# A change to a kernel

A Trainium2 kernel in raw Bass. Each change is traced through the code before it is run; then its result is given, and at the end why.

## The inputs

The reference program's inputs, by name, type and shape:

~~~text
x: float32 [4096, 256]
adj: float32 [4096, 4096]
L0_gnn_W: float32 [256, 256]
L0_gnn_b: float32 [256]
L1_gnn_W_sa: float32 [256, 256]
L1_gnn_a_sa: float32 [1, 512]
L1_gnn_W_gcnb: float32 [256, 256]
L1_gnn_b_gcnb: float32 [256]
L1_gnn_Wa: float32 [1, 512]
L1_gnn_ba: float32 [1]
L1_gnn_Wb: float32 [1, 512]
L1_gnn_bb: float32 [1]
~~~

## The kernel

This version passes the check below. Parts that the changes do not touch are left out, as marked.

~~~python
from contextlib import ExitStack
import numpy as np
import concourse.bass as bass
from concourse import mybir
ALU = mybir.AluOpType
ACT = mybir.ActivationFunctionType
AX = mybir.AxisListType.X
F32, F16, F8 = mybir.dt.float32, mybir.dt.float16, mybir.dt.float8e4
U8, U32 = mybir.dt.uint8, mybir.dt.uint32
RMAX = bass.bass_isa.ReduceOp.max
RADD = bass.bass_isa.ReduceOp.add
P = 128
N = 4096
D = 256
T = N // P
KD = D // P
PW = 256
NPAN = N // PW
NQ = NPAN // 2
PT = 4
SJ = 2
GS = T // SJ
NSTRIP = NQ * GS
RING = 6
SLOTS = 3
ZACT = 12
ZLAG = 12
OUTER = 16
LATE = 4
WTS = 13
WTS_AT = 6
WARM = 20
CH = 8
NCH = T // CH
NP = T // 2
YC = D + 1
GC = D + 2
HC = D + 1
NEX = 4
ROW = 272
WG = GC + NEX
WC = WG + D
EPS = 1e-5
F16_TOP = 32768.0
KAPPA = 16384.0
MU = 16384.0
X1S = 1024.0
PROJ = X1S * D ** 0.5
GSC = 0.5 / PROJ
PROD = ("M3", "M4", "M1", "M6", "M2", "M5", "M7")
NPROD = len(PROD)
NDIFF = 5
H1, H2 = slice(0, P), slice(P + 2, D + 2)
SLOPE = 0.01
EDGE, NONE = 8, 128
EDGE_VAL = 2.0 ** -6
XCUT = (0, 2, 4, 8, 16, 24, 32)
X1RING = 4
ER = 4
BASE = 16512
O_X = 0
O_Z = O_X + T * 2 * ROW * 2
O_Y = O_Z + T * 2 * ROW * 2
O_C = O_Y + T * 2 * ROW * 2
O_S = O_C + SLOTS * 2 * T * PW
O_L1 = O_S + 4 * CH * PW * 4
O_PERS = O_L1 + 16384
TOP = 229344 - BASE
class Steps:
    def __init__(self, eng, sem):
        self.eng, self.sem, self.n, self.base = eng, sem, 0, 0
    def then(self, ins):
        ins.then_inc(self.sem, 1)
        self.n += 1
    def sync(self):
        self.eng.wait_ge(self.sem, self.n + self.base)
def build(nc, x, adj, W0, b0, Wsa, asa, Wg, bg, Wa, ba, Wb, bb, out):
    def at(name, shape, dt, off):
        size = int(np.prod(shape[1:])) * mybir.dt.size(dt)
        assert off + size <= TOP, (name, off + size, TOP)
        return nc.alloc_sbuf_tensor_at(name, shape, dt, offset=BASE + off)
    class Area:
        def __init__(self, off, end):
            self.off, self.end = off, end
        def __call__(self, name, shape, dt):
            t = at(name, shape, dt, self.off)
            self.off += -(-int(np.prod(shape[1:])) * mybir.dt.size(dt) // 32) * 32
            assert self.off <= self.end, (name, self.off, self.end)
            return t
# ... lines 90 to 124 left out
    ta = area("ta", [P, T], F32)
    tb = area("tb", [P, T], F32)
    rr = area("rr", [P, T], F32)
    epsr = area("epsr", [P, T], F32)
    rab = area("rab", [P, T, 2], F32)
# ... lines 130 to 152 left out
    XM, BAB = column(len(XCUT) - 1), column(2)
    XMX, XALL, XG, SX, K64 = (column() for _ in range(5))
    TMP, WMX, WN, AL, IAL, WS = (column() for _ in range(6))
    HINVA, EXS, QSC, QB = (column() for _ in range(4))
    NM, NMAX, WZ, MH = (column() for _ in range(4))
    MH2 = column(2)
    BN, MV, VE, RS, DEG, REC = (
# ... lines 160 to 165 left out
    a8d = nc.dram_tensor("a8_scratch", [NPAN, P, T, PW], U8)
    x1d = nc.dram_tensor("x1_scratch", [N, D], F32)
    sld = nc.dram_tensor("sl_scratch", [N], F32)
    sl0d = nc.dram_tensor("sl0_scratch", [2 * PW], F32)
    hd = nc.dram_tensor("h_scratch", [P, T, 2 * ROW], F16)
    with ExitStack() as ctx:
        ps = ctx.enter_context(nc.psum_tensor("ps", [P, 8, 512], F32))
        block_sem = lambda name: ctx.enter_context(nc.semaphore(name))
        S = {}
        for name in (
# ... lines 176 to 181 left out
            "q_ready", "qa_ready", "hhi_ready", "hlo_ready", "nsr_ready",
            "nsr_max", "nmt_done", "nmax_ready", "arg_ready", "rr_ready", "sl_ready", "slt_done", "slrow_ready", "sl_out",
            "sl0_out", "ex_ready", "alpha_ready", "slb_ready", "masked", "exp_done", "ehigh_ready", "elow_ready",
            "diff_ready", "prod_done", "low_m34", "low_m1", "low_m52", "low_m67", "mid_read", "m52_read", "m67_read",
            "comb_ready", "ext_ready", "bias_ready", "echunk_done", "tile_done", "epsr_ready",
            "gates_ready", "tanh_ready", "gated_ready", "attend_done",
# ... lines 188 to 196 left out
        XTP = lambda t: ps[:, 4 + t % 2, 0:D]
        ZP = lambda t: ps[:, 6 + t % 2, 0:D]
        ACC = lambda n: ps[:, n % PT, 0:YC]
        U = lambda n: ps[:, n % PT, 0:D]
        BG = lambda n: ps[:, 4 + n % 2, 0:WG]
        BH, BT = ps[:, 6, 0:D], ps[:, 7, 0:D]
        FIRST_52 = (4, 7)
        PH = lambda b: ps[:, 4 + b, :]
# ... lines 205 to 208 left out
        def casts_until(s):
            mine = sum(on_act(i) for i in range(s + 1))
            return mine, s + 1 - mine
        def z_is_copied(eng, t):
            eng.wait_ge(*((S["zf_act"], t + 1) if t < ZACT else (S["zf_dve"], t + 1 - ZACT)))
        def g_sums(eng, p):
            eng.wait_ge(S["g_ready"], 2 * p + 2)
            eng.tensor_tensor(gb[:, 2, :], gb[:, 0, :], gb[:, 1, :], ALU.add)
            eng.tensor_tensor(fs[:, 0, :], gb[:, 0, H1], gb[:, 1, H2], ALU.subtract)
            eng.tensor_tensor(fs[:, 1:3, :], gb[:, 0:2, H1], gb[:, 0:2, H2], ALU.add).then_inc(S["gsum_ready"], 1)
        def h_place(n):
            return hst[:, n % 2] if n < T - 2 else fb[:, n]
        def differences(slot, op, p0, p1):
            a = pan[:, slot, 2 * p0:2 * p1, :].bitcast(U32).rearrange("p (q two) c -> p q (two c)", two=2)
            o = dd[:, p0:p1, 6 * P * 2:8 * ROW].bitcast(U32)
            part = lambda v, i: v[:, :, i * (P // 4):(i + 1) * (P // 4)]
            x11, x21, x12, x22 = range(4)
            plus, minus = ((x11, x22), (x21, x22), (x21, x11), (x12, x11), (x12, x22))[op]
            return part(o, op), part(a, plus), part(a, minus)
        DIFF_ORDER = (0, 2, 1, 3, 4)
        def gate(eng, sem, value, passed):
            eng.wait_ge(sem, value)
            eng.sem_inc(S[passed], 1)
        block = ctx.enter_context(nc.Block())
        @block.sync
        def _(sp):
# ... lines 235 to 248 left out
            def codes_when_cast(qq):
                for sem, n in zip(("cast_act", "cast_dve"), casts_until(qq * GS + GS - 1)):
                    sp.wait_ge(S[sem], n)
                for h in range(2):
                    sp.dma_start(a8d[2 * qq + h], codes[:, qq % SLOTS, h]).then_inc(codes_out[qq % SLOTS], 16)
# ... lines 254 to 258 left out
            for s in range(NSTRIP):
# ... lines 260 to 263 left out
                sp.dma_start(strip[:, s % RING], adj_view[:, g * SJ:(g + 1) * SJ, qq * 2 * PW:(qq + 1) * 2 * PW]
                             ).then_inc(strip_in[s % RING], 16)
                if s == WTS_AT:
                    load_weights()
                if s >= RING and (s - RING) % GS == GS - 1:
                    codes_when_cast((s - RING) // GS)
            last = (NQ - 3) % SLOTS
# ... lines 271 to 300 left out
            def sp_panel(s, m):
                gate(sp, S["masked"], s * NCH + NCH, "passed_sp")
                gate(sp, S["prod_done"], s * NPROD + NPROD, "passed_sp")
                sp.dma_start(pan[:, m], a8d[s + 2]).then_inc(panel_in[m], 16)
                sp.dma_start(slb[:, m, :], sld[bass.ds(s * PW + 2 * PW, PW)].partition_broadcast(P)
                             ).then_inc(slb_in[m], 16)
            def sp_rows(s):
                gate(sp, S["out_ready"], s + 1, "passed_sp")
                sp.dma_start(rows_of(out, bass.ds(s * PW, PW)), ot[:]).then_inc(out_sent, 16)
                gate(sp, S["x1r_used"], s + 1, "passed_sp")
                sp.dma_start(x1r[:], rows_of(x1d, bass.ds(s * PW + PW, PW))).then_inc(x1r_in, 16)
# ... lines 312 to 324 left out
        def _(pool):
# ... lines 326 to 339 left out
            def z_with_bias(n):
                if n >= 2:
                    pool.wait_ge(S["r_ready"], n - 1)
                z_is_copied(pool, n)
                pool.tensor_tensor(zb[:, n % 2, :], zf[:, n, 0:D], b0b[:], ALU.add).then_inc(S["zb_ready"], 1)
            for n in range(2):
                z_with_bias(n)
            for n in range(T):
# ... lines 348 to 352 left out
                if n == 3:
                    g_sums(pool, 0)
                if n >= 4 and n % 2 == 0:
                    g_sums(pool, (n - 2) // 2)
            def pool_bias(s):
                gate(pool, S["comb_ready"], s + 1, "passed_pool")
                pool.tensor_tensor(w[:], w[:], bgb[:].unsqueeze(1).broadcast_to([P, 2, D]), ALU.add
                                   ).then_inc(S["bias_ready"], 1)
            def pool_rstd(s):
                gate(pool, S["ystat_ready"], s + 1, "passed_pool")
                pool.tensor_tensor(sc1[:, RS2], sc1[:, VE2], sc[:, MH2], ALU.pow).then_inc(S["yrstd_ready"], 1)
                gate(pool, S["yrstd_ready"], s + 1, "passed_pool")
                for e in range(2):
                    c = SH2.start + e
                    p_ = pool.tensor_scalar(sc1[:, c:c + 1], sc1[:, RS2.start + e:RS2.start + e + 1],
                                            two(MV2, 2)[:, e, 0:1], -1.0, ALU.mult, ALU.mult)
                p_.then_inc(S["yshift_ready"], 1)
# ... lines 370 to 380 left out
        def cast_waits(eng, s):
            qq = s // GS
            eng.wait_ge(strip_in[s % RING], 16 * (s // RING + 1))
            if qq >= SLOTS:
                eng.wait_ge(S["acc_done"], PT * (qq - SLOTS + 1))
                eng.wait_ge(codes_out[qq % SLOTS], 32 * (qq // SLOTS))
        def codes_of(s):
            return codes[:, s // GS % SLOTS, :, s % GS * SJ:(s % GS + 1) * SJ, :].rearrange("p h j i -> p j h i")
        strip_of = lambda s: strip[:, s % RING].rearrange("p j (h i) -> p j h i", i=PW)
        def split_at(t):
            upto = lambda i: 0 if i < ZACT else min(i - 1, 3 * (i - ZACT) // 2 + 2)
            return range(upto(t - 1), T if t == T else upto(t))
        ACT_CASTS = [s for s in range(NSTRIP) if on_act(s)]
        DVE_CASTS = [s for s in range(NSTRIP) if not on_act(s)]
        @block.scalar
        def _(act):
            todo = iter(ACT_CASTS)
            def cast(count):
                for s in [next(todo) for _ in range(count)]:
                    cast_waits(act, s)
                    act.activation(codes_of(s), strip_of(s), ACT.Copy, scale=float(EDGE - NONE),
                                   bias=float(NONE)).then_inc(S["cast_act"], 1)
            def xt_copy(t):
                act.wait_ge(S["xt_done"], t + 1)
                if t >= 2:
                    act.wait_ge(S["z_done"], t - 1)
                act.copy(xt[:, t % 2, :], XTP(t)).then_inc(S["xt_ready"], 1)
            def z_copy(t):
                act.wait_ge(S["z_done"], t + 1)
                act.copy(zf[:, t, 0:D], ZP(t)).then_inc(S["zf_act"], 1)
            def y_hi(t):
                z_is_copied(act, t)
                if t == 0:
                    act.wait_ge(S["sx_ready"], 1)
                act.activation(y[:, t, 0, 0:D], zf[:, t, 0:D], ACT.Copy, scale=sc[:, SX]).then_inc(S["yhi_ready"], 1)
            for t in range(T):
                xt_copy(t)
                if 1 <= t <= ZACT:
                    z_copy(t - 1)
                for i in split_at(t):
                    y_hi(i)
                if t == ZACT - 1 or t > ZACT and t % 3 != 0:
                    cast(1)
            for t in split_at(T):
                y_hi(t)
            def x1t_copy(n):
                t = n
                act.wait_ge(S["x1t_done"], n + 1)
                if n >= 2:
                    act.wait_ge(S["proj_done"], n - 1)
                act.activation(x1t[:, n % 2, 0, :], BT, ACT.Copy, scale=X1S).then_inc(S["x1t_ready"], 1)
                act.wait_ge(S["x1_ready"], n + 1)
                act.dma_start(x1d[t * P:(t + 1) * P, :], x1[:, n % X1RING, :]).then_inc(x1_out[n % X1RING], 16)
            def proj_copies(n):
                t, p = n, n // 2
                if 0 < n < T - 1:
                    act.wait_ge(S["hlo_ready"], n)
                    act.dma_start(hd[:, n - 1, :], hst[:, (n - 1) % 2].rearrange("p k c -> p (k c)")
                                  ).then_inc(h_out[(n - 1) % 2], 16)
                act.wait_ge(S["proj_done"], n + 1)
                if n == 0:
                    act.wait_ge(S["alpha_ready"], 1)
                act.activation(q[:, t:t + 1], BG(n)[:, GC + 3:WG], ACT.Exp, scale=sc[:, QSC], bias=sc[:, QB]
                               ).then_inc(S["q_ready"], 1)
                act.activation(ex[:, t, :], BG(n)[:, GC:WG], ACT.Copy, scale=sc[:, EXS]).then_inc(S["ex_ready"], 1)
                if n % 2 == 0 and p >= 1:
                    act.wait_ge(S["gsum_ready"], p)
                    act.wait_ge(S["forms_ready"], p)
                act.activation(gb[:, n % 2, :], BG(n)[:, 0:GC], ACT.Copy, scale=GSC).then_inc(S["g_ready"], 1)
                act.wait_ge(S["q_ready"], n + 1)
                act.activation(qa[:, t:t + 1], q[:, t:t + 1], ACT.Copy, scale=1.0 / PROJ).then_inc(S["qa_ready"], 1)
                act.wait_ge(S["qa_ready"], n + 1)
                h = h_place(n)
                if 2 <= n < T - 2:
                    act.wait_ge(h_out[n % 2], 16 * (n // 2))
                act.activation(h[:, 0, D:HC], q[:, t:t + 1], ACT.Copy, scale=KAPPA)
                act.activation(h[:, 0, 0:D], BH, ACT.Copy, scale=qa[:, t:t + 1]).then_inc(S["hhi_ready"], 1)
            def forms_hi(p):
                act.wait_ge(S["gsum_ready"], p + 1)
                act.activation(fa4[:, p, 0:2, 0:P + 2], gb[:, 0:3:2, 0:P + 2], ACT.Copy)
                act.activation(fa4[:, p, 2:4, 0:P + 2], gb[:, 1:3, P:GC], ACT.Copy)
                act.activation(zz[:, p, 0:3 * D].rearrange("p (a b) -> p a b", b=D)[:, :, 0:P], fs[:], ACT.Copy
                               ).then_inc(S["ghi_ready"], 1)
            cast(1)
            x1t_copy(0)
            cast(1)
            proj_copies(0)
            x1t_copy(1)
            cast(1)
            proj_copies(1)
            x1t_copy(2)
            forms_hi(0)
            cast(1)
            proj_copies(2)
            x1t_copy(3)
            cast(1)
            proj_copies(3)
            cast(1)
            for n in range(PT + 2, T + 3):
                if n > PT + 2:
                    proj_copies(n - 3)
                more = n // PT + 1 < NQ and n < T
                if n - 2 < T:
                    x1t_copy(n - 2)
                if n % 2 == 0:
                    forms_hi((n - 3) // 2)
                if more:
                    cast(2)
            assert next(todo, None) is None
            def exp_chunk(s, slot, c, nth=0, first=False, behind={}):
                if not first:
                    gate(act, S["elow_ready"], s * NCH + c + 1 - ER, "passed_act")
                    if c == 0:
                        gate(act, slb_in[slot], nth * 16, "passed_act")
                for jj in range(CH):
                    jb = c * CH + jj
                    if jj in behind:
                        behind[jj](0)
                    e_ = act.activation(ec[:, c % ER, jj, :], slb[:, slot, :], ACT.Exp, scale=-(1 - SLOPE),
                                        bias=nsb[:, jb:jb + 1])
                e_.then_inc(S["exp_done"], 1)
            def high_chunk(s, c, first=False):
                if not first:
                    gate(act, S["echunk_done"], s * NCH + c + 1 - NCH, "passed_act")
                gate(act, S["masked"], s * NCH + c + 1, "passed_act")
                act.activation(em[:, c, 0], ec[:, c % ER], ACT.Copy, scale=MU / EDGE_VAL
                               ).then_inc(S["ehigh_ready"], 1)
            def gates(s, m):
                gate(act, S["ext_ready"], s + 1, "passed_act")
                for e in range(2):
                    for c in range(2):
                        act.activation(two(TH, 2)[:, c, e:e + 1], two(EXT, 2)[:, e, c:c + 1], ACT.Tanh,
                                       scale=sc[:, HINVA], bias=rab[:, bass.ds(s * 2 + e, 1), c]
                                       ).then_inc(S["tanh_ready"], 1)
                gate(act, S["tanh_ready"], s * 4 + 4, "passed_act")
                act.activation(sc1[:, ATT[m]], sc1[:, TH], ACT.Copy, scale=0.5, bias=0.5).then_inc(S["gates_ready"], 1)
            def gated(s, m, first=False):
                gate(act, S["gates_ready"], s + 1, "passed_act")
                gate(act, S["bias_ready"], s + 1, "passed_act")
                if not first:
                    gate(act, S["attend_done"], s, "passed_act")
                for e in range(2):
                    a_ = act.activation(wb[:, e, :], w[:, e, :], ACT.Copy, scale=two(ATT[m], 2)[:, 1, e:e + 1])
                a_.then_inc(S["gated_ready"], 1)
            def sigmoid(s):
                gate(act, S["attend_done"], s + 1, "passed_act")
                act.activation(sg[:], sg[:], ACT.Tanh, scale=sc[:, HINVA]).then_inc(S["sigmoid_ready"], 1)
            def norm(s, first=False):
                gate(act, S["yshift_ready"], s + 1, "passed_act")
                if not first:
                    gate(act, out_sent, s * 16, "passed_act")
                for e in range(2):
                    c, b = RS2.start + e, SH2.start + e
                    a_ = act.activation(ot[:, e, :], sg[:, e, :], ACT.Identity, scale=sc1[:, c:c + 1],
                                        bias=sc1[:, b:b + 1])
                a_.then_inc(S["out_ready"], 1)
            def low_m34(u):
                gate(act, S["prod_done"], u * NPROD + 2, "passed_act")
                act.copy(lc[:, 0:2, :], ps[:, 0:2, P + 2:2 * P + 4]).then_inc(S["low_m34"], 1)
            def low_m1(u):
                gate(act, S["prod_done"], u * NPROD + 3, "passed_act")
                act.copy(lc[:, 2, 0:P], ps[:, 2, P:2 * P]).then_inc(S["low_m1"], 1)
            def low_m52(u, first=False):
                gate(act, S["prod_done"], u * NPROD + 6, "passed_act")
                gate(act, S["mid_read"], u * 2 + 1, "passed_act")
                if first:
                    for i, bank in enumerate(FIRST_52):
                        a_ = act.copy(lc[:, i, :], ps[:, bank, P + 2:2 * P + 4])
                else:
                    a_ = act.copy(lc[:, 0:2, :], ps[:, 0:2, P + 2:2 * P + 4])
                a_.then_inc(S["low_m52"], 1)
            def low_m67(u, first=False):
                gate(act, S["prod_done"], u * NPROD + NPROD + first, "passed_act")
                gate(act, S["mid_read"], u * 2 + 2, "passed_act")
                act.copy(lc[:, 2:4, 0:P], ps[:, 2:4, P:2 * P]).then_inc(S["low_m67"], 1)
            def act_step(s, m, nth, ramp=False, second=False):
                n = 1 - m
                exp_chunk(s + 1, n, 0, nth)
                high_chunk(s, 2)
                if not ramp:
                    norm(s - 2, second)
                    low_m52(s)
                high_chunk(s, 3)
                if not ramp:
                    low_m67(s)
                gates(s, m)
                exp_chunk(s + 1, n, 1)
                if ramp:
                    low_m34(s + 1)
                high_chunk(s + 1, 0)
                exp_chunk(s + 1, n, 2)
                if not ramp:
                    low_m34(s + 1)
                exp_chunk(s + 1, n, 3)
                high_chunk(s + 1, 1)
                sigmoid(s - 1)
                gated(s, m)
                low_m1(s + 1)
            for sem, n in zip(("cast_act", "cast_dve"), casts_until(NSTRIP - 1)):
                act.wait_ge(S[sem], n)
            act.wait_ge(S["slb_ready"], 2)
            exp_chunk(0, 0, 0, first=True, behind={4: low_m34, 5: low_m1, 7: lambda u: low_m52(u, first=True)})
            exp_chunk(0, 0, 1, first=True, behind={6: lambda u: low_m67(u, first=True)})
            act.wait_ge(S["acc_done"], T)
            for j in range(SLOTS):
                act.wait_ge(codes_out[j], 32 * len(range(j, NQ, SLOTS)))
            high_chunk(0, 0, True)
            act.wait_ge(S["m52_read"], 1)
            low_m34(1)
            act.wait_ge(S["arg_ready"], 1)
            act.activation(rr[:], tb[:], ACT.Exp).then_inc(S["rr_ready"], 1)
            high_chunk(0, 1, True)
            exp_chunk(0, 0, 2, first=True)
            low_m1(1)
            for j in range(X1RING):
                act.wait_ge(x1_out[j], 16 * T // X1RING)
            act.wait_ge(S["proj_done"], T)
            exp_chunk(0, 0, 3, first=True)
            gates(0, 0)
            gated(0, 0, first=True)
            high_chunk(0, 2, True)
            high_chunk(0, 3, True)
            low_m52(1)
            exp_chunk(1, 1, 0, 1)
            exp_chunk(1, 1, 1)
            high_chunk(1, 0)
            low_m67(1)
            exp_chunk(1, 1, 2)
            high_chunk(1, 1)
            exp_chunk(1, 1, 3)
            act_step(1, 1, 2, ramp=True)
            act_step(2, 0, 2, second=True)
            with act.Fori(1, NPAN // 2 - 1) as k:
                act_step(k * 2 + 1, 1, k + 2)
                act_step(k * 2 + 2, 0, k + 2)
            high_chunk(NPAN - 1, 2)
            norm(NPAN - 3)
            low_m52(NPAN - 1)
            high_chunk(NPAN - 1, 3)
            low_m67(NPAN - 1)
            gates(NPAN - 1, 1)
            sigmoid(NPAN - 2)
            gated(NPAN - 1, 1)
            norm(NPAN - 2)
            for e in range(2):
                act.wait_ge(S["attend_done"], NPAN + e)
                act.activation(sg[:, e, :], sg[:, e, :], ACT.Tanh, scale=sc[:, HINVA]).then_inc(S["sigmoid_ready"], 1)
        @block.vector
        def _(dve):
            st = Steps(dve, S["dve_step"])
            todo = iter(DVE_CASTS)
            dve.memset(sc[:, MH], -0.5)
            dve.memset(sc[:, MH2], -0.5)
            dve.memset(y[:, :, 0, D:YC], 1.0)
            dve.memset(y[:, :, 1, D:YC], 0.0).then_inc(S["const_ready"], 1)
            def cast(count):
                for s in [next(todo) for _ in range(count)]:
                    cast_waits(dve, s)
                    dve.tensor_scalar(codes_of(s), strip_of(s), float(EDGE - NONE), float(NONE),
                                      ALU.mult, ALU.add).then_inc(S["cast_dve"], 1)
            def x_max(c):
                t0, t1 = XCUT[c], XCUT[c + 1]
                dve.wait_ge(x_in[c], 16)
                st.then(dve.tensor_reduce(sc[:, c:c + 1], xs[:, t0:t1, 0:D], mybir.AxisListType.XY, ALU.max,
                                          apply_absolute_value=True))
            def z_copy(t):
                dve.wait_ge(S["z_done"], t + 1)
                dve.tensor_copy(zf[:, t, 0:D], ZP(t)).then_inc(S["zf_dve"], 1)
            def z_bound():
                dve.wait_ge(S["w0_in"], 16)
                st.then(dve.scalar_tensor_tensor(out=wabs[:], in0=w0[:], scalar=-1.0, in1=w0[:], op0=ALU.mult,
                                                 op1=ALU.max))
                st.sync()
                dve.tensor_tensor(wabs[:, 0, :], wabs[:, 0, :], wabs[:, 1, :], ALU.add).then_inc(S["wabs_ready"], 1)
# ... lines 655 to 666 left out
            def y_lo(t):
                dve.wait_ge(S["yhi_ready"], t + 1)
                dve.scalar_tensor_tensor(out=y[:, t, 1, 0:D], in0=zf[:, t, 0:D], scalar=sc[:, SX],
                                         in1=y[:, t, 0, 0:D], op0=ALU.mult, op1=ALU.subtract
                                         ).then_inc(S["ylo_ready"], 1)
            def weight_column(k, c):
                dve.wait_ge(S["wts_in"], 16 * (WTS - 1))
                st.then(dve.scalar_tensor_tensor(out=wsum[:, 0:D], in0=wp[:, k, WG:WC], scalar=1.0,
                                                 in1=asab[:, c * D:(c + 1) * D], op0=ALU.mult, op1=ALU.mult,
                                                 accum_out=wp[:, k, GC + 2 + c:GC + 3 + c]))
                st.sync()
            def weight_squares():
                flat = lambda a: a.rearrange("p k c -> p (k c)")
                st.then(dve.tensor_tensor(flat(wsq[:]), flat(wp[:]), flat(wp[:]), ALU.mult))
                st.sync()
                dve.tensor_tensor(wsq[:, 1, :], wsq[:, 0, :], wsq[:, 1, :], ALU.add).then_inc(S["wsq_ready"], 1)
            def weight_norm():
                dve.wait_ge(S["wsum_ready"], 1)
                st.then(dve.tensor_reduce(sc[:, TMP], wsum[:], AX, ALU.max))
                st.sync()
                dve.tensor_scalar(sc[:, WMX], sc[:, TMP], 1e-30, None, ALU.max).then_inc(S["wnorm_ready"], 1)
            def weight_scale():
                dve.wait_ge(S["alpha_pow"], 1)
                st.then(dve.tensor_scalar(sc[:, AL], sc[:, WN], F16_TOP / D ** 0.5, None, ALU.mult))
                st.sync()
                st.then(dve.reciprocal(sc[:, IAL], sc[:, AL]))
                st.sync()
                st.then(dve.tensor_scalar(sc[:, HINVA], sc[:, IAL], 1.0 / EDGE_VAL, None, ALU.mult))
                st.then(dve.tensor_scalar(bgb[:], bgb[:], sc[:, AL], 0.5 * EDGE_VAL, ALU.mult, ALU.mult))
                dve.memset(hst[:, :, :, HC:ROW], 0.0)
                st.then(dve.tensor_scalar(sc[:, EXS], sc[:, IAL], 1.0 / PROJ, None, ALU.mult))
                st.then(dve.tensor_scalar(sc[:, QSC], sc[:, IAL], -SLOPE / PROJ, None, ALU.mult))
                st.then(dve.tensor_scalar(sc[:, WS], sc[:, AL], D ** 0.5, None, ALU.mult))
                dve.tensor_scalar(sc[:, QB], sc[:, IAL], -SLOPE * F16_TOP, None, ALU.mult).then_inc(S["alpha_ready"], 1)
            def weight_parts(part):
                st.sync()
                if part == 0:
                    st.then(dve.tensor_scalar(wps[:, :, 0, :], wp[:], sc[:, WS], None, ALU.mult))
                else:
                    dve.scalar_tensor_tensor(out=wps[:, :, 1, :], in0=wp[:], scalar=sc[:, WS], in1=wps[:, :, 0, :],
                                             op0=ALU.mult, op1=ALU.subtract).then_inc(S["wps_ready"], 1)
            z_bound()
            for c in range(len(XCUT) - 1):
                x_max(c)
            st.sync()
            dve.tensor_reduce(sc[:, XMX], sc[:, XM], AX, ALU.max).then_inc(S["xmax_part"], 1)
            z_scale()
            for t in range(ZACT, T):
                z_copy(t)
                for i in split_at(t):
                    y_lo(i)
                if t % 3 != 1:
                    cast(1)
                if 22 <= t < 26:
                    weight_column((t - 22) // 2, t % 2)
                if t == 26:
                    weight_squares()
                if t == 30:
                    weight_norm()
            for t in split_at(T):
                y_lo(t)
            def forms_lo(p):
                dve.wait_ge(S["ghi_ready"], p + 1)
                dve.tensor_tensor(fa4[:, p, 0:2, P + 2:2 * P + 4], gb[:, 0:3:2, 0:P + 2], fa4[:, p, 0:2, 0:P + 2],
                                  ALU.subtract)
                dve.tensor_tensor(fa4[:, p, 2:4, P + 2:2 * P + 4], gb[:, 1:3, P:GC], fa4[:, p, 2:4, 0:P + 2],
                                  ALU.subtract)
                z = zz[:, p, 0:3 * D].rearrange("p (a b) -> p a b", b=D)
                dve.tensor_tensor(z[:, :, P:D], fs[:], z[:, :, 0:P], ALU.subtract).then_inc(S["forms_ready"], 1)
            def h_lo(n):
                t, h = n, h_place(n)
                dve.wait_ge(S["hhi_ready"], n + 1)
                dve.scalar_tensor_tensor(out=h[:, 1, D:HC], in0=q[:, t:t + 1], scalar=KAPPA, in1=h[:, 0, D:HC],
                                         op0=ALU.mult, op1=ALU.subtract)
                dve.scalar_tensor_tensor(out=h[:, 1, 0:D], in0=BH, scalar=qa[:, t:t + 1],
                                         in1=h[:, 0, 0:D], op0=ALU.mult, op1=ALU.subtract
                                         ).then_inc(S["hlo_ready"], 1)
            def difference(slot, op, p0=0, p1=NP):
                o, a, b = differences(slot, op, p0, p1)
                return dve.scalar_tensor_tensor(out=o, in0=b, scalar=0x7f7f7f7f, in1=a, op0=ALU.bitwise_and,
                                                op1=ALU.bitwise_xor)
            def x1t_lo(n):
                dve.wait_ge(S["x1t_ready"], n + 1)
                dve.scalar_tensor_tensor(out=x1t[:, n % 2, 1, :], in0=BT, scalar=X1S,
                                         in1=x1t[:, n % 2, 0, :], op0=ALU.mult, op1=ALU.subtract
                                         ).then_inc(S["x1t_lo_ready"], 1)
            def degree(n):
                ln = lnst[:, n % 2, :]
                dve.wait_ge(S["acc_done"], n + 1)
                if n >= 2:
                    dve.wait_ge(S["x1_ready"], n - 1)
                st.then(dve.tensor_scalar(ln[:, DEG], ps[:, n % PT, D:YC], 1.0 / EDGE_VAL, 1.0, ALU.mult, ALU.max))
                st.then(dve.scalar_tensor_tensor(out=U(n), in0=U(n), scalar=sc[:, K64], in1=zf[:, n, 0:D],
                                                 op0=ALU.mult, op1=ALU.add))
                st.sync()
                st.then(dve.reciprocal(ln[:, REC], ln[:, DEG]))
            def residual(n):
                ln = lnst[:, n % 2, :]
                st.sync()
                dve.wait_ge(S["zb_ready"], n + 1)
                dve.scalar_tensor_tensor(out=U(n), in0=U(n), scalar=ln[:, REC], in1=zb[:, n % 2, :], op0=ALU.mult,
                                         op1=ALU.add).then_inc(S["r_ready"], 1)
                if n >= X1RING:
                    dve.wait_ge(x1_out[n % X1RING], 16 * (n // X1RING))
                    dve.wait_ge(S["x1t_done"], n - X1RING + 1)
                dve.wait_ge(S["r_ready"], n + 1)
                st.then(dve.scalar_tensor_tensor(out=x1[:, n % X1RING, :], in0=U(n), scalar=0.0,
                                                 in1=xs[:, n, 0:D], op0=ALU.max, op1=ALU.add))
            def stats(n):
                ln = lnst[:, n % 2, :]
                st.sync()
                st.then(dve.bn_stats(ln[:, BN], x1[:, n % X1RING, :]))
                st.sync()
                st.then(dve.bn_aggr(ln[:, MV], ln[:, BN]))
                st.sync()
                dve.tensor_scalar(ln[:, VE], ln[:, 7:8], EPS, None, ALU.add).then_inc(S["stat_ready"], 1)
            def normalize(n):
                ln = lnst[:, n % 2, :]
                dve.wait_ge(S["rstd_ready"], n + 1)
                dve.tensor_scalar(x1[:, n % X1RING, :], x1[:, n % X1RING, :], ln[:, 6:7], ln[:, RS], ALU.subtract,
                                  ALU.mult).then_inc(S["x1_ready"], 1)
            def head(n):
                degree(n)
                residual(n)
                stats(n)
            weight_scale()
            for part in range(2):
                weight_parts(part)
            head(0)
            cast(1)
            normalize(0)
            head(1)
            x1t_lo(0)
            normalize(1)
            cast(1)
            head(2)
            h_lo(0)
            normalize(2)
            x1t_lo(1)
            cast(1)
            head(3)
            h_lo(1)
            x1t_lo(2)
            normalize(3)
            forms_lo(0)
            cast(1)
            h_lo(2)
            x1t_lo(3)
            cast(2)
            head(4)
            h_lo(3)
            normalize(4)
            cast(1)
            for n in range(PT + 2, T + 3):
                more = n // PT + 1 < NQ and n < T
                if n - 1 < T:
                    degree(n - 1)
                if n == T + 2:
                    dve.wait_ge(S["ex_ready"], T)
                    dve.tensor_scalar(nsr[:], ex[:, :, 3], -1.0, None, ALU.mult).then_inc(S["nsr_ready"], 1)
                    dve.wait_ge(S["nsr_ready"], 1)
                    dve.tensor_reduce(sc[:, NM], nsr[:], AX, ALU.max).then_inc(S["nsr_max"], 1)
                    dve.tensor_copy(slc[:], ex[:, :, 2]).then_inc(S["sl_ready"], 1)
                if PT + 2 < n < T + 2:
                    h_lo(n - 3)
                if n - 1 < T:
                    residual(n - 1)
                if n - 2 < T:
                    x1t_lo(n - 2)
                if n - 1 < T:
                    stats(n - 1)
                if n % 2 == 0 and n < T + 2:
                    forms_lo((n - 3) // 2)
                if more:
                    cast(1)
                if n - 1 < T:
                    normalize(n - 1)
                if more:
                    cast(1)
                if T - 2 <= n <= T:
                    if n == T - 2:
                        dve.wait_ge(panel_in[0], 16)
                    for op in (DIFF_ORDER[0:2], DIFF_ORDER[2:4], DIFF_ORDER[4:])[n - T + 2]:
                        difference(0, op, 0, NP - 2).then_inc(S["diff_ready"], 1)
            assert next(todo, None) is None
            g_sums(dve, NP - 1)
            dve.tensor_scalar(nsb[:], ex[:, :, 3], -(1 - SLOPE), None, ALU.mult).then_inc(S["slb_ready"], 1)
            dve.wait_ge(S["nmt_done"], 1)
            dve.tensor_reduce(sc[:, NMAX], ps[:, 5, P:2 * P], AX, ALU.max).then_inc(S["nmax_ready"], 1)
            for m in range(2):
# ... lines 857 to 859 left out
            forms_lo(NP - 1)
            for op in DIFF_ORDER:
                difference(0, op, NP - 2, NP).then_inc(S["diff_ready"], 1)
            def row_ends():
                h_lo(T - 1)
                dve.wait_ge(S["slt_done"], 1)
                dve.tensor_scalar(slrow[:], ps[0:T, 5, 0:P], sc[0:T, NMAX], None, ALU.min
                                  ).then_inc(S["slrow_ready"], 1)
            def row_factors():
                for c in range(2):
                    st.then(dve.tensor_scalar(rab[:, :, c], ex[:, :, c], sc[:, BAB.start + c:BAB.start + c + 1], 0.5,
                                              ALU.add, ALU.mult))
                dve.wait_ge(S["sl_ready"], 1)
                st.then(dve.tensor_scalar(ta[:], slc[:], sc[:, NMAX], None, ALU.subtract))
                st.then(dve.tensor_scalar(tb[:], slc[:], SLOPE, sc[:, QB], ALU.mult, ALU.add))
                st.sync()
                st.then(dve.tensor_scalar(ta[:], ta[:], 0.0, 1 - SLOPE, ALU.max, ALU.mult))
                st.sync()
                dve.tensor_tensor(tb[:], tb[:], ta[:], ALU.add).then_inc(S["arg_ready"], 1)
            def denominators():
                dve.wait_ge(S["rr_ready"], 1)
                dve.tensor_scalar(epsr[:], rr[:], EPS * MU * KAPPA, 1e-30, ALU.mult, ALU.max
                                  ).then_inc(S["epsr_ready"], 1)
            def mask_chunk(s, slot, c):
                gate(dve, S["exp_done"], s * NCH + c + 1, "passed_dve")
                dve.scalar_tensor_tensor(out=ec[:, c % ER], in0=ec[:, c % ER], scalar=1.0,
                                         in1=pan[:, slot, c * CH:(c + 1) * CH, :].bitcast(F8), op0=ALU.min,
                                         op1=ALU.mult).then_inc(S["masked"], 1)
            def low_chunk(s, c):
                gate(dve, S["ehigh_ready"], s * NCH + c + 1, "passed_dve")
                dve.scalar_tensor_tensor(out=em[:, c, 1], in0=ec[:, c % ER], scalar=MU / EDGE_VAL, in1=em[:, c, 0],
                                         op0=ALU.mult, op1=ALU.subtract).then_inc(S["elow_ready"], 1)
            def some_differences(u, slot, ops, done=NPROD):
                gate(dve, S["prod_done"], (u - 1) * NPROD + done, "passed_dve")
                for op in ops:
                    difference(slot, op).then_inc(S["diff_ready"], 1)
            def middle(u):
                gate(dve, S["low_m34"], u + 1, "passed_dve")
                dve.tensor_tensor(m34[:], ps[:, 0:2, 0:P + 2], lc[:, 0:2, :], ALU.add).then_inc(S["mid_read"], 1)
                gate(dve, S["mid_read"], u * 2 + 1, "passed_dve")
                st.then(dve.tensor_tensor(t134[:], halves(m34)[:, 0, :], halves(m34)[:, 1, :], ALU.add))
            def middle_m1(u):
                gate(dve, S["low_m1"], u + 1, "passed_dve")
                st.sync()
                st.then(dve.tensor_tensor(t134[:], lc[:, 2, 0:P], t134[:], ALU.add))
                st.sync()
                dve.tensor_tensor(t134[:], ps[:, 2, 0:P], t134[:], ALU.add).then_inc(S["mid_read"], 1)
            def read_52(u, first=False):
                gate(dve, S["low_m52"], u + 1, "passed_dve")
                if first:
                    for i, bank in enumerate(FIRST_52):
                        s_ = dve.tensor_tensor(s52[:, i, :], ps[:, bank, 0:P + 2], lc[:, i, :], ALU.add)
                else:
                    s_ = dve.tensor_tensor(s52[:], ps[:, 0:2, 0:P + 2], lc[:, 0:2, :], ALU.add)
                s_.then_inc(S["m52_read"], 1)
            def add_52(u, first=False):
                wq = w[:].rearrange("p e (h c) -> p (e h) c", c=P)
                if not first:
                    gate(dve, S["gated_ready"], u, "passed_dve")
                gate(dve, S["m52_read"], u + 1, "passed_dve")
                for e, c in ((0, 0), (1, P)):
                    e_ = dve.tensor_tensor(two(EXT, 2)[:, e, :], s52[:, e, c:c + 2], m34[:, e, c:c + 2], ALU.add)
                e_.then_inc(S["ext_ready"], 1)
                st.then(dve.tensor_tensor(wq[:, 1:3, :], halves(s52), halves(m34), ALU.add))
            def sums_52(u):
                read_52(u)
                add_52(u)
            def read_67(u):
                gate(dve, S["low_m67"], u + 1, "passed_dve")
                dve.tensor_tensor(s67[:], ps[:, 2:4, 0:P], lc[:, 2:4, 0:P], ALU.add).then_inc(S["m67_read"], 1)
            def add_67(u):
                wq = w[:].rearrange("p e (h c) -> p (e h) c", c=P)
                gate(dve, S["m67_read"], u + 1, "passed_dve")
                st.then(dve.tensor_tensor(s67[:], s67[:], t134[:].unsqueeze(1).broadcast_to([P, 2, P]), ALU.add))
                st.sync()
                dve.tensor_tensor(wq[:, 0:4:3, :], s67[:], wq[:, 1:3, :], ALU.subtract).then_inc(S["comb_ready"], 1)
            def sums_67(u):
                read_67(u)
                add_67(u)
            def attend(s, m, first=False):
                tiles = bass.ds(s * 2, 2)
                h = ps[:, 4 + 2 * m:6 + 2 * m, :]
                gate(dve, S["echunk_done"], s * NCH + NCH, "passed_dve")
                if first:
                    dve.wait_ge(S["epsr_ready"], 1)
                st.then(dve.tensor_tensor(sc1[:, D2], h[:, :, D], epsr[:, tiles], ALU.add))
# ... lines 946 to 949 left out
                st.then(dve.scalar_tensor_tensor(out=sc1[:, CE], in0=sc1[:, RE2], scalar=KAPPA * EDGE_VAL / 2,
                                                 in1=two(ATT[m], 2)[:, 0, :], op0=ALU.mult, op1=ALU.mult))
                if not first:
                    gate(dve, S["out_ready"], s, "passed_dve")
                st.sync()
# ... lines 955 to 998 left out
                dve.tensor_scalar(one(VE2), two(MV2, 2)[:, e, 1:2], EPS, None, ALU.add).then_inc(S["ystat_ready"], 1)
                dve.wait_ge(S["yrstd_ready"], NPAN + e)
                if e == 0:
                    dve.wait_ge(out_sent, 16 * (NPAN - 1))
                dve.tensor_scalar(ot[:, e, :], sg[:, e, :], two(MV2, 2)[:, e, 0:1], one(RS2), ALU.subtract, ALU.mult
                                  ).then_inc(S["out_ready"], 1)
            def dve_step(s, m, nth, ramp=False):
                n = 1 - m
                gate(dve, panel_in[n], nth * 16, "passed_dve")
                mask_chunk(s + 1, n, 0)
                low_chunk(s, 3)
                if not ramp:
                    sums_67(s)
                    some_differences(s + 1, n, DIFF_ORDER)
                mask_chunk(s + 1, n, 1)
                low_chunk(s + 1, 0)
                if ramp:
                    middle(s + 1)
                attend(s - 1, n, ramp)
                mask_chunk(s + 1, n, 2)
                if not ramp:
                    middle(s + 1)
                low_chunk(s + 1, 1)
                middle_m1(s + 1)
                statistics(s - 1)
                mask_chunk(s + 1, n, 3)
                low_chunk(s + 1, 2)
                sums_52(s + 1)
            middle(0)
            middle_m1(0)
            some_differences(1, 1, DIFF_ORDER[0:2], done=4)
            mask_chunk(0, 0, 0)
            read_67(0)
            row_ends()
            read_52(0, first=True)
            for i in range(2):
                dve.wait_ge(h_out[i], 16 * (T - 2) // 2)
            low_chunk(0, 0)
            add_52(0, first=True)
            add_67(0)
            some_differences(1, 1, DIFF_ORDER[2:], done=NPROD + 1)
            mask_chunk(0, 0, 1)
            row_factors()
            middle(1)
            low_chunk(0, 1)
            mask_chunk(0, 0, 2)
            mask_chunk(0, 0, 3)
            low_chunk(0, 2)
            middle_m1(1)
            denominators()
            low_chunk(0, 3)
            mask_chunk(1, 1, 0)
            sums_52(1)
            low_chunk(1, 0)
            mask_chunk(1, 1, 1)
            sums_67(1)
            mask_chunk(1, 1, 2)
            low_chunk(1, 1)
            dve.wait_ge(panel_in[0], 32)
            some_differences(2, 0, DIFF_ORDER)
            mask_chunk(1, 1, 3)
            low_chunk(1, 2)
            dve_step(1, 1, 2, ramp=True)
            dve_step(2, 0, 2)
            n0, per_pair = st.n, 2 * 11
            with dve.Fori(1, NPAN // 2 - 1) as k:
                st.n, st.base = n0, k * per_pair - per_pair
                dve_step(k * 2 + 1, 1, k + 2)
                dve_step(k * 2 + 2, 0, k + 2)
                assert st.n - n0 == per_pair, st.n - n0
            st.n, st.base = n0 + (NPAN // 2 - 2) * per_pair, 0
            low_chunk(NPAN - 1, 3)
            sums_67(NPAN - 1)
            attend(NPAN - 2, 0)
            statistics(NPAN - 2)
            for e in range(2):
                attend_tile(NPAN - 1, 1, e)
        @block.tensor
        def _(pe):
            pe.wait_ge(S["const_ready"], 2)
            for _ in range(WARM):
                pe.transpose(ps[:, 4, 0:P], ident[:], ident[:])
            def xt_step(t):
                c = max(i for i, t0 in enumerate(XCUT) if t0 <= t)
                pe.wait_ge(x_in[c], 16)
                if t >= 2:
                    pe.wait_ge(S["xt_ready"], t - 1)
                for k in range(KD):
                    mm = pe.transpose(XTP(t)[:, k * P:(k + 1) * P], xs[:, t, k * P:(k + 1) * P], ident[:])
                mm.then_inc(S["xt_done"], 1)
            def z_step(t):
                pe.wait_ge(S["xt_ready"], t + 1)
                if t == 0:
                    pe.wait_ge(S["w0_in"], 16)
                if t >= 2:
                    z_is_copied(pe, t - 2)
                for k in range(KD):
                    mm = pe.matmul(ZP(t), xt[:, t % 2, k * P:(k + 1) * P], w0[:, k, :], start=(k == 0),
                                   stop=(k == KD - 1))
                mm.then_inc(S["z_done"], 1)
            def rows_cast(qq, jb):
                strip_nr = qq * GS + jb // SJ
                mine = 0 if on_act(strip_nr) else 1
                pe.wait_ge(S[("cast_act", "cast_dve")[mine]], casts_until(strip_nr)[mine])
            def sum_rows(n, j0, j1):
                qq, h, e = n // PT, n % PT // 2, n % 2
                for jb in range(j0, j1):
                    if jb % SJ == 0 and n % PT == 0:
                        rows_cast(qq, jb)
                    for part in range(2):
                        mm = pe.matmul(ACC(n), codes[:, qq % SLOTS, h, jb, e * P:(e + 1) * P].bitcast(F8),
                                       y[:, jb, part, 0:YC], start=(jb == 0 and part == 0),
                                       stop=(jb == T - 1 and part == 1))
                if j1 == T:
                    mm.then_inc(S["acc_done"], 1)
            def pass0_rows(jb):
                pe.wait_ge(S["ylo_ready"], jb + 1)
                for n in range(PT):
                    sum_rows(n, jb, jb + 1)
            def t_step(n):
                pe.wait_ge(S["x1_ready"], n + 1)
                if n >= 1:
                    pe.wait_ge(S["x1t_lo_ready"], n)
                else:
                    z_is_copied(pe, T - 1)
                for k in range(KD):
                    mm = pe.transpose(BT[:, k * P:(k + 1) * P], x1[:, n % X1RING, k * P:(k + 1) * P], ident[:])
                mm.then_inc(S["x1t_done"], 1)
            def p_step(n):
# ... lines 1128 to 1134 left out
                for b, c0, c1 in ((BG(n), 0, WG), (BH, WG, WC)):
                    for k in range(KD):
                        for x_part, w_part in ((0, 0), (0, 1), (1, 0)):
                            mm = pe.matmul(b, x1t[:, n % 2, x_part, k * P:(k + 1) * P],
                                           wps[:, k, w_part, c0:c1], start=(k == 0 and x_part + w_part == 0),
                                           stop=(k == KD - 1 and x_part == 1))
                mm.then_inc(S["proj_done"], 1)
            for t in range(T + 1):
# ... lines 1143 to 1157 left out
            def sum_tile(n, between):
                pe.wait_ge(S["stat_ready"], n - PT + 1)
                for i in range(4):
                    sum_rows(n, i * T // 4, (i + 1) * T // 4)
                    for step, j in between.get(i, ()):
                        step(j)
# ... lines 1164 to 1237 left out
            def e_half(m, c, e):
                for i in range(CH):
                    jb = c * CH + i
                    for e_part, h_part in ((0, 0), (0, 1), (1, 0)):
                        mm = pe.matmul(PH(2 * m + e)[:, 0:HC], em[:, c, e_part, i, e * P:(e + 1) * P],
                                       fb[:, jb, h_part, 0:HC], start=(jb == 0 and e_part + h_part == 0),
                                       stop=(jb == T - 1 and e_part == 1))
                return mm
            def e_chunk(s, m, c):
                gate(pe, S["elow_ready"], s * NCH + c + 1, "passed_pe")
                e_half(m, c, 0)
                e_half(m, c, 1).then_inc(S["echunk_done"], 1)
            def free_products(s, m, nth):
                gate(pe, S["m52_read"], s + 1, "passed_pe")
                gate(pe, panel_in[1 - m], nth * 16, "passed_pe")
                product(1 - m, "M3")
                product(1 - m, "M4")
            def outer_products(s, m):
                gate(pe, S["m67_read"], s + 1, "passed_pe")
                gate(pe, S["diff_ready"], s * NDIFF + (2 * NDIFF + 1), "passed_pe")
                product(1 - m, "M1")
                gate(pe, S["diff_ready"], s * NDIFF + (2 * NDIFF + 2), "passed_pe")
                product(1 - m, "M6")
            def onto_products(s, m):
                gate(pe, S["mid_read"], s * 2 + 3, "passed_pe")
                gate(pe, S["diff_ready"], s * NDIFF + 3 * NDIFF, "passed_pe")
                product(1 - m, "M2")
                product(1 - m, "M5")
            def last_product(s, m):
                gate(pe, S["mid_read"], s * 2 + 4, "passed_pe")
                product(1 - m, "M7")
# ... lines 1269 to 1306 left out
_INS = ['x', 'adj', 'L0_gnn_W', 'L0_gnn_b', 'L1_gnn_W_sa', 'L1_gnn_a_sa', 'L1_gnn_W_gcnb', 'L1_gnn_b_gcnb',
        'L1_gnn_Wa', 'L1_gnn_ba', 'L1_gnn_Wb', 'L1_gnn_bb']
def kernel(**inputs):
# ... lines 1310 to 1315 left out
    for name in _INS:
        a = _np.ascontiguousarray(inputs[name])
        arrays[f"in_{name}_dram"] = a
        args.append(nc.dram_tensor(f"in_{name}_dram", a.shape, _mybir.dt.from_np(a.dtype), kind="ExternalInput").ap())
    o = nc.dram_tensor("out_0_dram", (N, D), _mybir.dt.float32, kind="ExternalOutput").ap()
# ... lines 1321 to 1324 left out
~~~

## The check

Each version is built for the chip and then run in the instruction-level simulator with its race detector on. The run must end, and the outputs must be finite and agree with the reference within bounds. A version can fail by a data race, a semaphore race, a deadlock, NaN or inf, wrong values, a read of memory that it has not written, or a refusal by the build. The simulator fills memory that was never written with NaN and refuses most reads of bytes that still belong to an earlier tile. The race detector takes semaphore waits and drains, with what follows from them, as order. Queue order serves between TensorE's matmuls and transposes, except in the row-tile case below; on another engine it does not order a compute instruction's write after an earlier compute instruction's read, whatever the distance. It also counts as data races, when nothing orders them, two engines on one PSUM bank and 32-partition quadrant, reads included; two matmuls from different row tiles of one tiling mode into one bank and quadrant; and two Pool instructions in which different Q7 cores both read or both write the same 16 partitions, the cores being counted from each operand's start partition. A wait on an engine's compute instruction covers its earlier compute instructions. Most reads of SBUF or PSUM bytes last written under another tensor's name are refused, padding included.

## Change 1, to the kernel above

~~~diff
--- before.py
+++ after.py
@@ -28,7 +28,7 @@
 OUTER = 16
 LATE = 4
 WTS = 13
-WTS_AT = 6
+WTS_AT = 8
 WARM = 20
 CH = 8
 NCH = T // CH
@@ -419,7 +419,7 @@
                     z_copy(t - 1)
                 for i in split_at(t):
                     y_hi(i)
-                if t == ZACT - 1 or t > ZACT and t % 3 != 0:
+                if t >= 11 and t % 2 == 1:
                     cast(1)
             for t in split_at(T):
                 y_hi(t)
@@ -461,9 +461,9 @@
                 act.activation(fa4[:, p, 2:4, 0:P + 2], gb[:, 1:3, P:GC], ACT.Copy)
                 act.activation(zz[:, p, 0:3 * D].rearrange("p (a b) -> p a b", b=D)[:, :, 0:P], fs[:], ACT.Copy
                                ).then_inc(S["ghi_ready"], 1)
-            cast(1)
+            cast(3)
             x1t_copy(0)
-            cast(1)
+            cast(2)
             proj_copies(0)
             x1t_copy(1)
             cast(1)
@@ -473,9 +473,8 @@
             cast(1)
             proj_copies(2)
             x1t_copy(3)
-            cast(1)
             proj_copies(3)
-            cast(1)
+            cast(2)
             for n in range(PT + 2, T + 3):
                 if n > PT + 2:
                     proj_copies(n - 3)
@@ -587,22 +586,22 @@
             high_chunk(0, 0, True)
             act.wait_ge(S["m52_read"], 1)
             low_m34(1)
-            act.wait_ge(S["arg_ready"], 1)
-            act.activation(rr[:], tb[:], ACT.Exp).then_inc(S["rr_ready"], 1)
+            exp_chunk(0, 0, 2, first=True)
             high_chunk(0, 1, True)
-            exp_chunk(0, 0, 2, first=True)
             low_m1(1)
             for j in range(X1RING):
                 act.wait_ge(x1_out[j], 16 * T // X1RING)
             act.wait_ge(S["proj_done"], T)
             exp_chunk(0, 0, 3, first=True)
+            exp_chunk(1, 1, 0, 1)
+            low_m52(1)
+            high_chunk(0, 2, True)
+            high_chunk(0, 3, True)
+            exp_chunk(1, 1, 1)
+            act.wait_ge(S["arg_ready"], 1)
+            act.activation(rr[:], tb[:], ACT.Exp).then_inc(S["rr_ready"], 1)
             gates(0, 0)
             gated(0, 0, first=True)
-            high_chunk(0, 2, True)
-            high_chunk(0, 3, True)
-            low_m52(1)
-            exp_chunk(1, 1, 0, 1)
-            exp_chunk(1, 1, 1)
             high_chunk(1, 0)
             low_m67(1)
             exp_chunk(1, 1, 2)
@@ -715,7 +714,7 @@
                 z_copy(t)
                 for i in split_at(t):
                     y_lo(i)
-                if t % 3 != 1:
+                if t % 2 == 0:
                     cast(1)
                 if 22 <= t < 26:
                     weight_column((t - 22) // 2, t % 2)
@@ -796,6 +795,7 @@
             cast(1)
             normalize(0)
             head(1)
+            cast(2)
             x1t_lo(0)
             normalize(1)
             cast(1)
@@ -803,7 +803,7 @@
             h_lo(0)
             normalize(2)
             x1t_lo(1)
-            cast(1)
+            cast(2)
             head(3)
             h_lo(1)
             x1t_lo(2)
@@ -812,11 +812,11 @@
             cast(1)
             h_lo(2)
             x1t_lo(3)
-            cast(2)
+            cast(1)
             head(4)
             h_lo(3)
             normalize(4)
-            cast(1)
+            cast(2)
             for n in range(PT + 2, T + 3):
                 more = n // PT + 1 < NQ and n < T
                 if n - 1 < T:
@@ -1034,22 +1034,22 @@
             for i in range(2):
                 dve.wait_ge(h_out[i], 16 * (T - 2) // 2)
             low_chunk(0, 0)
+            mask_chunk(0, 0, 1)
+            some_differences(1, 1, DIFF_ORDER[2:], done=NPROD + 1)
+            middle(1)
+            low_chunk(0, 1)
             add_52(0, first=True)
             add_67(0)
-            some_differences(1, 1, DIFF_ORDER[2:], done=NPROD + 1)
-            mask_chunk(0, 0, 1)
-            row_factors()
-            middle(1)
-            low_chunk(0, 1)
             mask_chunk(0, 0, 2)
+            middle_m1(1)
             mask_chunk(0, 0, 3)
             low_chunk(0, 2)
-            middle_m1(1)
-            denominators()
+            row_factors()
             low_chunk(0, 3)
             mask_chunk(1, 1, 0)
             sums_52(1)
             low_chunk(1, 0)
+            denominators()
             mask_chunk(1, 1, 1)
             sums_67(1)
             mask_chunk(1, 1, 2)
~~~

### Trace

1. Hunks, in the diff's order.
 - `WTS_AT` 6 to 8: `load_weights()` follows strip 8 on the SP queue.
 - ACT tile loop: cast condition becomes odd t from 11 (`codes`, `cast_act`).
 - ACT head: cast counts 1,1,1,1,1,1 become 3,2,1,1,0,2.
 - ACT ramp: `exp_chunk(0,0,2)` moves before `high_chunk(0,1)`; `rr`, `gates`, `gated` move after `exp_chunk(1,1,1)`; `low_m52(1)` and the high chunks move up (`ec`, `em`, `lc`, `rr`, `wb`).
 - DVE tile loop: casts at even t.
 - DVE head: casts 1,1,1,1,2,1 plus the first one are redistributed, one `cast(2)` being added after `head(1)`.
 - DVE ramp: `mask_chunk(0,0,1)`, differences, `middle(1)` and `low_chunk(0,1)` move before `add_52(0)`/`add_67(0)`; `middle_m1(1)`, `row_factors` and `denominators` move (`m34`, `t134`, `s52`, `s67`, `w`, `ps`).

2. Does `load_weights` come too late? With RING 6, strip 8 reuses the slot of strip 2, which is cast in the early trips of the tile loops. The printed first user of `wts_in` is `weight_column` at t = 22. `load_weights` is left out, so nothing is claimed of its waits; no printed line needs the weights before those casts.

3. Do the cast totals still empty the iterators? `NSTRIP` = 8 * 16 = 128.
 - ACT before: t = 11, plus 13 values in 13..31 not divisible by 3, is 14; head 6; main loop n = 6..27, 22 trips of 2, is 44: 64. After: 11 + 9 + 44 = 64.
 - DVE before: 13 + 7 + 44 = 64. After: 10 (even 12..30) + (1+2+1+2+1+1+2 = 10) + 44 = 64.
 Both asserts hold.

4. Can pass 0 starve? If the engines alternate strips, it needs 8 casts of each, and the loops give 11 and 10. At t = 14 rows 0..4 have `y`, needing strips 0..2; ACT and DVE have each cast 2 by then. The casts keep ahead.

5. Can pass 1 (strips 16..31) lock up? ACT has 14 casts before `x1t_copy(0)` and 16 before `proj_copies(0)`; the second number is unchanged. DVE has 11 after `head(0)`, 13 after `head(1)`, 14 only after `normalize(1)`, hence after `x1t_lo(0)`, which waits on PE's `t_step(0)`. Under alternation the 14th DVE cast serves the third quarter of tile 4. A lock would need `t_step(0)` placed after that quarter. The `between` lists are left out, so this stays open and is no basis for a verdict.

6. ACT ramp: does `exp_chunk(1,1,0,1)` overwrite live `ec`? It gates `elow_ready` at 1*4+0+1-4 = 1, so `low_chunk(0,0)` has read slot 0. `exp_chunk(1,1,1)` gates 2. `low_m52(1)` gates `mid_read` 3, covering the `middle(1)` read of `lc[:, 0:2]`. `gates` reads `rab`, written in `row_factors` before `arg_ready`; the `arg_ready` wait still precedes `gates(0,0)`.

7. Is there a cycle in the ramp? ACT waits on `arg_ready` after `high_chunk(0,3)` (`masked` 4) and `exp_chunk(1,1,1)` (`elow_ready` 2). DVE issues `mask_chunk(0,0,3)` and `low_chunk(0,1)` before `row_factors`. DVE's `low_chunk(0,2)` needs `high_chunk(0,2)`, which ACT reaches first. `sums_52(1)` waits `gated_ready` 1, whose ACT chain needs only `ext_ready`, `bias_ready` and `arg_ready`, all earlier. No cycle among printed lines.

8. DVE ramp: what does `middle(1)` write? `dve.tensor_tensor(m34[:], ...)`, then, after `gate(dve, S["mid_read"], u * 2 + 1, ...)` (3), `st.then(dve.tensor_tensor(t134[:], ...))`. Neither name carries a panel index.
 `add_52(0)` reads `m34` for `EXT` and for `wq[:, 1:3, :]`; `add_67(0)` reads `t134`. Formerly both ran before `middle(1)`. Now `m34` holds panel 1's M3+M4 sums and `t134` holds panel 1's partial sum without M1, in place of panel 0's complete one. Panel 0's combination is therefore wrong.

9. Are the new reads at least ordered? For `m34`: the write increments `mid_read`, and `middle(1)` itself waits for 3, so `add_52` is ordered after it. For `t134`: the write increments only `dve_step`. What waits follow before `add_67`'s `s67[:] + t134[:]`?
 - `low_chunk(0,1)` waits `ehigh_ready` 2. ACT's `high_chunk(0,1)` waited `masked` 2, from `mask_chunk(0,0,1)`, issued before `middle(1)`; ACT's other earlier waits do not name the `t134` write either.
 - `add_52(0, first=True)` waits `m52_read` 1, from the earlier `read_52(0)`.
 - `add_67(0)` waits `m67_read` 1, from the earlier `read_67(0)`, and its `st.sync()` comes only after the reading instruction.
 No wait covers the write. The old order was closed: `low_m67(0)` waited `mid_read` 2, from the final `t134` write of `middle_m1(0)`, and `m67_read` followed from it.

10. Does queue order rescue this DVE write-then-read? The Trainium skill's VectorE page says the DRAIN does not make a same-engine read-after-write safe; a semaphore or an intervening DVE operation removed the stale read on silicon. Several operations intervene here, so the silicon may read the new bytes, but the check takes waits and drains as order, and VectorE has no queue-order exemption.

11. Do the later accesses close? `middle_m1(1)` begins its arithmetic with `st.sync()`, covering `add_67`'s read of `t134`. `read_52(1)` rewrites `s52` after `add_67`'s `st.sync()` covered `add_52`. `read_67(1)` rewrites `s67` after `low_m67(1)`, behind `gated(0)` and `bias_ready`, hence behind `comb_ready`.

12. Weighing. Moving `middle(1)` over `add_52(0)`/`add_67(0)` does two things on every schedule: `add_67(0)` reads a `t134` whose last DVE write nothing orders, and panel 0 gets panel 1's sums. The race is met during the run, before outputs are compared, so the forecast is a data race on `t134`. If the detector let the distance count for a read after a write, the failure would be wrong values in the first 256 rows.

Verdict before the run: it fails with a data race (chance of passing: 3 in 100).

### Result

The version failed with a data race.

~~~text
RaceCondition: Single-core race (core 0)
READ(t134_103) without proper synchronization with prior op WRITE(t134_103) which is DVE instruction #622, but this READ is only synchronized with DVE instructions through #621.
Prior Instruction I-3979 : DVE TensorTensor out=[dt.float32@t134_103_set:[[128, 128], [1, 128]]] in=[dt.float32@m34_76_set+2:[[260, 128], [1, 128]], dt.float32@m34_76_set+130:[[260, 128], [1, 128]]] op=AluOpType.add  update:S[dve_step]++1
[cut]
~~~

## Trying a fix

Steps 8 and 9 found this. I-3979, DVE instruction #622, is `middle(1)` adding the two `m34` halves into `t134`; it only raises `dve_step`. The READ, covered through #621, is `add_67(0)`. Panel 0 must consume `m34` and `t134` before `middle(1)` rewrites them.

~~~diff
--- before.py
+++ after.py
@@ -1037,8 +1037,8 @@
             mask_chunk(0, 0, 1)
             some_differences(1, 1, DIFF_ORDER[2:], done=NPROD + 1)
-            middle(1)
             low_chunk(0, 1)
             add_52(0, first=True)
             add_67(0)
+            middle(1)
             mask_chunk(0, 0, 2)
             middle_m1(1)
~~~

`add_67(0)` now reads panel 0's closed `t134`, and its `st.sync()` covers that read and `add_52(0)`'s reads of `m34` before `middle(1)` writes. `mid_read` 3 comes later, but the moved steps need nothing from it. The main risk was hidden by the race: ACT now waits in `low_m52(1)` before `high_chunk(0, 2)`, while the PE ramp order is left out; moved `ec` and `em` writes may also meet overlapping earlier buffers. Chance of passing: 70 in 100.

The patched version passed the check.

The pass confirms that the order of `middle(1)` and `add_67(0)` was the fault; the patched version was not run on a chip. The patch cures it without an added wait. It gives up only the early `middle(1)`, which now also follows `low_chunk(0, 1)`; every other hunk stays. The forecast's two risks rested partly on left-out PE lines and buffer layouts, and neither showed. No printed line shows another place to mend.

## Why change 1 failed

The deciding rule is the check's: semaphore waits and drains order DVE, queue position does not. Before the change, `add_67(0)` read what `middle_m1(0)` left, ordered through `mid_read` 2, `low_m67` and `m67_read`, and its own `st.sync()` covered the reads before `middle(1)` wrote.

A chip would be harmed (not run): `m34` is waited for, so `add_52(0)` certainly takes panel 1's sums. An added sync alone would leave those wrong values.

The trace in hindsight. The trace's forecast was right, by the right cause; steps 8 and 9 decided it.

Step 1 is false in "casts 1,1,1,1,2,1 plus the first one": those six calls already include the one after `head(0)` and sum to 7, the total that step 3 uses. The other counts hold: 14+6+44 and 11+9+44 are 64 for ACT; 13+7+44 and 10+10+44 are 64 for DVE.

Step 7 is too narrow in "needs only": after the change ACT reaches `gated(0, 0)` only after `low_m52(1)`, which waits for `prod_done` 13 and `mid_read` 3. The patched version keeps that ACT order and its run ended, so no deadlock follows.

Steps 2 and 5 left doubts about `load_weights` and the `between` lists. The patched version keeps those edits, so the simulator meets no fault there. The second fault, panel 1's sums in panel 0, is absent from the patched version.

To carry over. When a producer for the next panel is moved ahead of a consumer of the current one, check whether the scratch carries a panel index. If it does not, as with `m34` and `t134`, look for overwritten values, and for a wait or an explicit drain that covers the last write, even on the same engine; between TensorE's matmuls and transposes queue order serves, except for two matmuls from different row tiles of one tiling mode into one bank and quadrant.
